# Macaron block: feed-forward, causal attention and feed-forward over two sequences

A Trainium2 kernel in raw Bass, and a series of changes to it. Each change is traced through the code, then its result is given.

The kernel runs a feed-forward pass from `x` to `x1`, causal attention per batch from `x1` to `x2`, and a second feed-forward pass from `x2` to `out`. Attention takes NT = 8 query tiles of TT = 512 tokens. In step j, `over_pairs` and the groups after it subtract the maximum from stored score blocks, form probabilities as high and low halves, and accumulate `values`, while scores for the next two steps are produced beside them. The result of tile j - 1 is finished in step j: the tensor engine's `output` writes four row blocks alternately into `ps_x[:, 0]` and `ps_x[:, 1]`, and the vector engine's `output` divides them, adds a residual loaded by the sync engine and leaves the sum to be stored. Every engine runs its own instruction stream, and counting semaphores such as `out_psum`, `x2_done`, `xr_in` and `x2_stored` order them.

## The inputs

The reference program's inputs, by name, type and shape:

~~~text
L0_attn_x: float32 [2, 4096, 256]
L0_attn_Wq: float32 [256, 256]
L0_attn_bq: float32 [256]
L0_attn_Wk: float32 [256, 256]
L0_attn_bk: float32 [256]
L0_attn_Wv: float32 [256, 256]
L0_attn_bv: float32 [256]
L0_attn_Wo: float32 [256, 256]
L0_attn_bo: float32 [256]
L0_ffn_mix_kernel: float32 [3, 256]
L0_ffn_W1: float32 [9, 256, 64]
L0_ffn_b1: float32 [9, 64]
L0_ffn_W2: float32 [9, 64, 256]
L0_ffn_b2: float32 [9, 256]
L0_ffn_Wo1: float32 [256, 64]
L0_ffn_bo1: float32 [64]
L0_ffn_Wo2: float32 [64, 9]
L0_ffn_bo2: float32 [9]
L0_ffn_gamma: float32 [256]
L0_ffn_beta: float32 [256]
~~~

## The kernel

This version passes the check below. Parts that the changes do not touch are left out, as marked.

~~~python
import concourse.bass as bass
from concourse import mybir
from contextlib import ExitStack
F32 = mybir.dt.float32
F16 = mybir.dt.float16
ALU = mybir.AluOpType
ACT = mybir.ActivationFunctionType
AX = mybir.AxisListType
P = 128
B, S, D = 2, 4096, 256
NP, DM = 9, 64
DC = D // P
TT = 512
SUB = TT // P
NTT = B * S // TT
NT = S // TT
HC = (DM + NP * DM) // P
EPS = 1e-5
XS = 64.0
WS = 64.0
QS = 32.0
BETA = 1.0 / 16
P_LOG = 8.317766166719343
MASKED = -1e30
AHEAD = 5
SETS = 7
EARLY = 5
RING = 10
def macaron(nc, x, Wq, bq, Wk, bk, Wv, bv, Wo, bo, mix, W1, b1, W2, b2, Wo1, bo1, Wo2, bo2,
            gamma, beta, out):
    x1 = nc.dram_tensor("x1_scratch", (B, S, D), F32, kind="Internal").ap()
    x2 = nc.dram_tensor("x2_scratch", (B, S, D), F32, kind="Internal").ap()
    def tiles(a):
        return a.rearrange("b (t u p) d -> (b t) p u d", u=SUB, p=P)
    x_t, x1_t, x2_t, out_t = tiles(x), tiles(x1), tiles(x2), tiles(out)
    ctx = ExitStack()
    with ctx:
        def sb(name, shape, dt=F32):
            return ctx.enter_context(nc.sbuf_tensor(name, shape, dt))
        def sem(name):
            return ctx.enter_context(nc.semaphore(name))
        def cols(a, at, n):
            return a[:, bass.ds(at, n)]
# ... lines 44 to 47 left out
            def __init__(self, tensor):
                self.tensor, self.at = tensor, 0
            def take(self, n, dt=F32):
                words = n if dt == F32 else n // 2
                part = self.tensor[:, self.at:self.at + words]
                self.at += words
                assert self.at <= self.tensor.shape[1]
                return part if dt == F32 else part.bitcast(dt)
        f1, f2 = Region(R1), Region(R2)
        NTC = S + 2
        nT = f1.take(DC * NTC)
        Ns = f1.take(SUB * D)
        N = R3[:, :]
# ... lines 61 to 76 left out
        X_AT = (RING * SUB * TT) - NT * SUB * D
        assert f1.at <= X_AT
        X = R1[:, X_AT:]
        y = f2.take(SUB * D)
        z = f2.take(SUB * D)
        xb = f2.take(SUB * D)
        a1, a2, a3 = Region(R1), Region(R2), Region(R3)
        ring = a1.take(RING * SUB * TT)
        KT_hi = a2.take(DC * S, F16)
        KT_lo = a2.take(DC * S, F16)
        KV_hi = a2.take(S // P * D, F16)
        KV_lo = a2.take(S // P * D, F16)
        q_hi = a3.take(2 * DC * TT, F16)
        q_lo = a3.take(2 * DC * TT, F16)
        pf = a3.take(2 * TT)
        p_hi = a3.take(SUB * TT, F16)
        p_lo = a3.take(SUB * TT, F16)
        U = a3.take(DC * TT)
        xr = a3.take(SUB * D)
        rows_in = [cols(X, i * SUB * D, SUB * D) for i in range(EARLY)]
        rows_in += [a3.take(SUB * D)] * (NT - EARLY)
        xr_beside = rows_in[NT - 1]
        run_max = sb("run_max", [P, TT])
        max_row = sb("max_row", [P, TT])
        max_col = sb("max_col", [P, SUB])
        rden = sb("rden", [P, SUB])
        w1_hi = sb("w1_hi", [P, DC, HC * P], F16)
        w1_lo = sb("w1_lo", [P, DC, HC * P], F16)
        w2_hi = sb("w2_hi", [P, HC, D], F16)
        w2_lo = sb("w2_lo", [P, HC, D], F16)
        wqk_hi = sb("wqk_hi", [P, DC, D], F16)
        wqk_lo = sb("wqk_lo", [P, DC, D], F16)
        wvo = sb("wvo", [P, DC, D + 8])
        wo2 = sb("wo2", [DM + 1, NP])
        b1c = sb("b1c", [P, HC])
        bo1c = sb("bo1c", [DM, 1])
        kmix = sb("kmix", [P, DC, 3])
        gamma_b = sb("gamma_b", [P, D])
        beta_b = sb("beta_b", [P, D])
        bo_b = sb("bo_b", [P, D])
# ... lines 117 to 137 left out
        PS = ctx.enter_context(nc.psum_tensor("PS", [P, 8, TT], F32))
        ps_h, ps_m, ps_o, ps_n = PS[:, 0:2, :], PS[:, 2:4, :], PS[:, 4:6, :], PS[:, 6, :]
        ps_route = PS[:, 7, 0:SUB * 16].rearrange("p (u e) -> p u e", u=SUB)[:, :, 0:NP]
        ps_oh = PS[:, 7, TT // 2:].bitcast(F16)
        ps_s, ps_u, ps_x = PS[:, 0:4, :], PS[:, 4:6, :], PS[:, 6:8, :]
        waited = sem("waited")
        weights_in, w2_cleared = sem("weights_in"), sem("w2_cleared")
# ... lines 145 to 162 left out
        o_psum, y_done, xb_done, x1_done, stored = (sem("o_psum"), sem("y_done"), sem("xb_done"), sem("x1_done"),
                                                    sem("stored"))
        a_hi, a_lo, aT_psum, aT_hi, aT_lo = sem("a_hi"), sem("a_lo"), sem("aT_psum"), sem("aT_hi"), sem("aT_lo")
        q_psum, q_hi_done, spare_free = sem("q_psum"), sem("q_hi_done"), [sem("spare_free0"), sem("spare_free1")]
        s_psum, abs_done, tri_done, max_done = sem("s_psum"), sem("abs_done"), sem("tri_done"), sem("max_done")
# ... lines 168 to 174 left out
        a_rows = [sem(f"a_rows{i}") for i in range(EARLY)]
        xr_in, x2_done, x2_stored = sem("xr_in"), sem("x2_done"), sem("x2_stored")
        block = ctx.enter_context(nc.Block())
        LOADS, ATTENTION_LOADS = 15, 8
        POOL_CONSTS = NP + 9
        def wait_apart(eng, semaphore, value):
            eng.wait_ge(semaphore, value)
            eng.sem_inc(waited, 1)
        def attention_over(eng):
            wait_apart(eng, x2_done, SUB * NTT)
        def slot(t):
            return t & (NT - 1)
        BLOCKS = SUB * NT * (NT + 1) // 2
        def within(eng, value, largest):
            if isinstance(value, int):
                return value
            return eng.snap(nc.s_assert_within(value, 0, largest, skip_runtime_bounds_check_because="loop bounds"))
        def blocks(eng, b, j, m):
            return within(eng, b * BLOCKS + 2 * (j * (j + 1)) + SUB * m, B * BLOCKS)
        def ring_at(eng, j, m):
            if isinstance(j, int) and isinstance(m, int):
                return (j * (j + 1) // 2 + m) % RING * (SUB * TT)
            return within(eng, (((j * (j + 1)) >> 1) + m) % RING * (SUB * TT), (RING - 1) * SUB * TT)
        def spare(j):
            return 2 * NT - 1 if is_int(j, NT - 1) else 2 + 2 * j
        SPARE = 2 * NT
        def has_next(j, n):
            return not isinstance(j, int) or j + n < NT
        KEYS = 3
        def has_keys(j):
            return not isinstance(j, int) or EARLY <= j + KEYS < NT
        def key_bank(t):
            return 4 if t % 2 == 0 else 0
        SPARE_BANK = 6
        def rows_wait(eng, b, t):
            if isinstance(t, int) and t < EARLY:
                eng.wait_ge(a_rows[t], b + 1)
            else:
                eng.wait_ge(a_done, b * (NT - EARLY) + t - EARLY + 1)
        def has_o(j):
            return not isinstance(j, int) or j >= 1
        def is_int(j, value):
            return isinstance(j, int) and j == value
        def rows4(a):
            return a.rearrange("p (u d) -> p u d", u=SUB)
        def dram_tile(a, i):
            return a[bass.ds(i, 1)].rearrange("a p u d -> p (a u) d")
        def over_steps(eng, step):
            for j in range(3):
                step(j)
            with eng.Fori(3, NT - 3) as j:
                step(j)
            for j in range(NT - 3, NT):
                step(j)
        def over_pairs(eng, j, pair):
            if isinstance(j, int) and j < 2:
                return
            pair(0)
            if not is_int(j, 2):
                with eng.Fori(1, j - 1) as m:
                    pair(m)
        def over_turns(eng, turn):
            for t in range(-AHEAD, 1):
                turn(t)
            with eng.Fori(1, NTT - AHEAD) as t:
                turn(t)
            for t in range(NTT - AHEAD, NTT + 1):
                turn(t)
        FIRST_SET = 2
        assert AHEAD == EARLY and FIRST_SET + EARLY == SETS
        def early(t):
            return isinstance(t, int) and t < AHEAD
        def rows_set(ph, t):
            if ph == 1 and early(t):
                return FIRST_SET + t
            return 3 if early(t) and t % 2 == 1 else 1
        def first_of(ph, t):
            k = t - (NTT - EARLY) if isinstance(t, int) else -1
            return [k] if ph == 0 and 0 <= k < EARLY else []
        def normal_rows(t):
            return cols(N, t * SUB * D, SUB * D) if early(t) else Ns
        def beside(ph, t):
            return {2: 1, 3: 2}.get(t) if ph == 1 and isinstance(t, int) else None
        def counted(ph, t):
            return ph * (NTT - EARLY) + t
        def rows_bank(t, c):
            return PS[:, 4, :] if early(t) and t < AHEAD - 1 and c == 1 else ps_n
        FOLD_STEPS = 4 + 2 * DC
        def is_tile(t):
            return not isinstance(t, int) or 0 <= t < NTT
        @block.sync
        def _(sp):
            def load(dst, src, columns=False):
                sp.dma_start(dst, src, allow_slow_non_contiguous=columns).then_inc(weights_in, 16)
# ... lines 269 to 290 left out
                def load(dst, src, columns=False):
                    sp.dma_start(dst, src, allow_slow_non_contiguous=columns).then_inc(attention_weights_in, 16)
# ... lines 293 to 299 left out
            def ffn(ph, src, dst):
                g0 = ph * NTT
                def load_rows(t):
                    at = cols(X, slot(t) * SUB * D, SUB * D)
                    if isinstance(t, int) and t <= AHEAD:
                        sp.dma_start(rows4(at), dram_tile(src, t)).then_inc(x_first[t], 16)
                        return
                    n = ph * (NTT - AHEAD - 1) + t - AHEAD - 1
                    if not is_int(n, 0):
                        wait_apart(sp, x_in, 16 * n)
                    sp.dma_start(rows4(at), dram_tile(src, t)).then_inc(x_in, 16)
                def store(t):
                    wait_apart(sp, x1_done, g0 + t + 2)
                    wait_apart(sp, stored, 16 * (g0 + t + NT))
                    sp.dma_start(dram_tile(dst, t), rows4(cols(N, slot(t) * SUB * D, SUB * D))).then_inc(stored, 16)
                for t in range(NT) if ph == 0 else range(EARLY, NT):
                    load_rows(t)
# ... lines 317 to 320 left out
                else:
                    sp.wait_ge(x2_stored, 16 * NTT + 1)
                store(0)
                load_rows(NT)
                with sp.Fori(1, NTT - NT) as t:
                    store(t)
                    load_rows(t + NT)
                if ph == 0:
                    for t in range(EARLY):
                        store(NTT - NT + t)
                        load_first(x1_t, 0, [t])
                with sp.Fori(NTT - NT + (EARLY if ph == 0 else 0), NTT) as t:
                    store(t)
            def load_first(src, i, tiles):
                for t in tiles:
                    sp.dma_start(rows4(rows_in[t]), dram_tile(src, i + t)).then_inc(f_in[t], 16)
            def attention(b):
                def load_keys(t):
                    sp.dma_start(rows4(rows_in[t]), dram_tile(x1_t, b * NT + t)).then_inc(a_in, 16)
                def load_residual(j, rows=xr):
                    s = b * NT + j
                    if rows is xr:
                        sp.wait_ge(x2_stored, 16 * (s - 1 if is_int(j, NT - 1) else s) + 1)
                    sp.dma_start(rows4(rows), dram_tile(x1_t, s)).then_inc(xr_in, 16)
                def store(j, rows=xr):
                    s = b * NT + j
                    sp.wait_ge(x2_done, SUB * s + SUB)
                    sp.dma_start(dram_tile(x2_t, s), rows4(rows)).then_inc(x2_stored, 16)
                sp.wait_ge(stored, 16 * (NTT + NT))
                sp.wait_ge(x2_stored, 16 * (b * NT) + 1)
                load_keys(EARLY)
                load_residual(0)
                store(0)
                load_residual(1)
                for t in range(EARLY + 1, NT):
                    sp.wait_ge(aT_lo, DC * (b * NT + t) + DC)
                    sp.wait_ge(a_lo, b * NT + t)
                    load_keys(t)
                    store(t - EARLY)
                    load_residual(t - EARLY + 1)
                with sp.Fori(NT - EARLY, NT - 3) as j:
                    store(j)
                    load_residual(j + 1)
                sp.wait_ge(aT_lo, DC * (b * NT + NT) + DC)
                sp.wait_ge(a_lo, b * NT + NT)
                sp.wait_ge(xr_in, 16 * (b * NT + NT - 2))
                load_residual(NT - 2, xr_beside)
                store(NT - 3)
                sp.wait_ge(xr_in, 16 * (b * NT + NT - 1))
                load_residual(NT - 1)
                first = (x1_t, (b + 1) * NT) if b + 1 < B else (x2_t, 0)
                sp.wait_ge(pv_done, blocks(sp, b, NT - 1, 0) + SUB)
                load_first(*first, range(EARLY - 1))
                store(NT - 2, xr_beside)
                sp.wait_ge(pv_done, blocks(sp, b, NT - 1, 1) + SUB)
                load_first(*first, range(EARLY - 1, EARLY))
                store(NT - 1)
            sp.sem_inc(x2_stored, 1)
            sp.sem_inc(stored, 16 * NT)
            ffn(0, x_t, x1_t)
            for b in range(B):
                attention(b)
            ffn(1, x2_t, out_t)
            sp.wait_ge(stored, 16 * (2 * NTT + NT))
        @block.gpsimd
        def _(pool):
            g = nc.gpsimd
            g.memset(th[DM:DM + 1, :], 1.0).then_inc(pool_const, 1)
            pool.wait_ge(pool_const, 1)
            g.memset(ident[:, :], 0.0).then_inc(pool_const, 1)
            g.memset(tri[:, :], 0.0).then_inc(pool_const, 1)
            g.memset(expand[:, :, :], 1.0).then_inc(pool_const, 1)
# ... lines 393 to 419 left out
            def ffn(ph):
                g0 = ph * NTT
                def result(t):
                    pool.wait_ge(z_done, g0 + t + 1)
                    g.tensor_tensor(rows4(z), rows4(z), gamma_b[:, :].unsqueeze(1).to_broadcast([P, SUB, D]),
                                    ALU.mult).then_inc(r_mid, 1)
                    pool.wait_ge(r_mid, g0 + t + 1)
                    pool.wait_ge(xb_done, g0 + t + 1)
                    g.tensor_tensor(cols(N, slot(t) * SUB * D, SUB * D), z, xb, ALU.add).then_inc(x1_done, 1)
                def turn(t):
# ... lines 430 to 435 left out
                    if is_tile(t):
                        pool.wait_ge(x1_done, g0 + t + 1)
                        g.tensor_tensor(rows4(xb), rows4(cols(X, slot(t) * SUB * D, SUB * D)),
                                        beta_b[:, :].unsqueeze(1).to_broadcast([P, SUB, D]), ALU.add)\
                            .then_inc(xb_done, 1)
# ... lines 441 to 453 left out
            def attention(b):
                def key_scale(t, i):
                    if t > EARLY:
                        pool.wait_ge(a_done, b * (NT - EARLY) + t - EARLY)
                    value = b * (NT - EARLY) + t - EARLY + 1
                    norm_scale(value, i, (a_var, a_eps, a_rstd, a_neg, a_part), scale=XS)
                    wait_apart(pool, a_part, value)
                    g.tensor_scalar(shift[:, i, :], shift[:, i, :], XS * BETA, None, ALU.add).then_inc(a_shift, 1)
                def key_low(t):
                    pool.wait_ge(a_hi, b * NT + t + 1)
                    g.tensor_tensor(cols(KV_lo, t * SUB * D, SUB * D), rows_in[t], cols(KV_hi, t * SUB * D, SUB * D),
                                    ALU.subtract).then_inc(a_lo, 1)
                pool.wait_ge(x1_done, NTT + 1)
                pool.wait_ge(pv_done, b * BLOCKS + SUB)
                for t in range(EARLY):
                    key_low(t)
                for t in range(EARLY, NT):
                    key_scale(t, FIRST_SET)
                    key_low(t)
                first_scales(b + 1, range(EARLY))
# ... lines 474 to 481 left out
            ffn(0)
            with pool.Fori(0, B) as b:
                attention(b)
            attention_over(pool)
            ffn(1)
        @block.vector
        def _(dve):
# ... lines 489 to 540 left out
            dve.sem_inc(hm_done, 2)
            dve.sem_inc(aT_lo, DC)
            dve.sem_inc(plo_done, 2)
            dve.sem_inc(spare_free[0], 1)
            dve.sem_inc(spare_free[1], 1)
            def row_sums(src, at, i, stat_done):
                for u in range(SUB):
                    ins = v.bn_stats(st[:, i, u, :], cols(src, at + u * D, D))
                ins.then_inc(stat_done, 1)
            def row_moments(i, stat_done, var_done, value):
                wait_apart(dve, stat_done, value)
                for u in range(SUB):
                    ins = v.bn_aggr(mv[:, i, u, :], st[:, i, u, :])
                ins.then_inc(var_done, 1)
# ... lines 555 to 559 left out
            def ffn(ph):
# ... lines 561 to 584 left out
                def input_moments(t):
                    row_moments(rows_set(ph, t), n_stat, n_var, counted(ph, t + 1))
# ... lines 587 to 611 left out
                def result_sums(t):
                    dve.wait_ge(y_done, 2 * (g0 + t) + 4)
                    row_sums(y, 0, 0, r_stat)
# ... lines 615 to 641 left out
                def masked_low(t, c):
                    dve.wait_ge(hhi_done, HC * (g0 + t) + c + 1)
                    v.tensor_tensor(cols(hlo, c * TT, TT), cols(hm, (c % 2) * TT, TT), cols(hhi, c * TT, TT),
                                    ALU.subtract).then_inc(hlo_done, 1)
                def turn(t):
                    second, choice, mix, normal = is_tile(t), is_tile(t + 1), is_tile(t + 2), is_tile(t - 1)
                    rows = is_tile(t + AHEAD) and not (ph == 1 and early(t + AHEAD))
                    if ph == 0 and is_int(t, -2):
                        prepare_first()
# ... lines 651 to 676 left out
                    if second:
                        masked(t, 4)
                        masked_low(t, 3)
                    if rows:
                        input_sums(t + AHEAD)
                    elif first_of(ph, t):
                        first_stats(0, first_of(ph, t))
                    if second:
                        masked_low(t, 4)
                    if rows:
                        input_moments(t + AHEAD)
                    if mix:
# ... lines 689 to 701 left out
                if ph == 1:
                    dve.wait_ge(z_done, g0 + NTT)
                    dve.wait_ge(xb_done, g0 + NTT)
                    v.tensor_tensor(rows4(z), rows4(z), gamma_b[:, :].unsqueeze(1).to_broadcast([P, SUB, D]),
                                    ALU.mult).then_inc(r_mid, 1)
                    dve.wait_ge(r_mid, g0 + NTT)
                    v.tensor_tensor(cols(N, slot(NTT - 1) * SUB * D, SUB * D), z, xb, ALU.add).then_inc(x1_done, 1)
            def attention(b):
                def key_stats(t, i):
                    n = b * (NT - EARLY) + t - EARLY
                    dve.wait_ge(a_in, 16 * n + 16)
                    if not isinstance(t, int) or t > EARLY:
                        dve.wait_ge(a_shift, n)
                    row_sums(rows_in[NT - 1], 0, i, a_stat)
                    row_moments(i, a_stat, a_var, n + 1)
                def key_rows(t):
                    rows = rows_in[t]
                    dve.wait_ge(f_scaled, b * EARLY + t + 1)
                    for u in range(SUB):
                        ins = v.tensor_scalar(cols(rows, u * D, D), cols(rows, u * D, D), key_rstd[:, t, u:u + 1],
                                              key_shift[:, t, u:u + 1], ALU.mult, ALU.add)
                    ins.then_inc(a_rows[t], 1)
                def keyT_low(t, c, bank):
                    dve.wait_ge(aT_hi, DC * (b * NT + t) + c + 1)
                    v.tensor_tensor(cols(KT_lo, c * S + t * TT, TT), PS[:, bank + c, :],
                                    cols(KT_hi, c * S + t * TT, TT), ALU.subtract).then_inc(aT_lo, 1)
                def key_lows(t):
                    for c in range(DC):
                        keyT_low(t, c, key_bank(t))
                def q_low(j, c):
                    dve.wait_ge(q_hi_done, DC * (b * NT + j) + c + 1)
                    at = (j & 1) * (DC * TT) + c * TT
                    v.scalar_tensor_tensor(out=cols(q_lo, at, TT), in0=ps_x[:, c, :], scalar=QS / (XS * WS),
                                           in1=cols(q_hi, at, TT), op0=ALU.mult, op1=ALU.subtract)\
                        .then_inc(spare_free[c], 1)
# ... lines 737 to 743 left out
                            .then_inc(tri_done, 1)
                        dve.wait_ge(tri_done, SUB * (b * NT + j) + i + 1)
                    if isinstance(m, int) and m == 0 and i == 0:
                        v.tensor_copy(run_max[:, :], cols(ring, at, TT)).then_inc(max_done, 1)
                    else:
                        dve.wait_ge(max_done, n)
                        v.tensor_tensor(run_max[:, lo:], run_max[:, lo:], cols(ring, at, TT - lo), ALU.max)\
                            .then_inc(max_done, 1)
                def shifted(i, diagonal, ring_n):
                    lo = i * P if diagonal else 0
                    at = ring_n + i * TT + lo
                    v.tensor_tensor(cols(ring, at, TT - lo), cols(ring, at, TT - lo), max_row[:, lo:], ALU.subtract)\
                        .then_inc(sub_done, 1)
                def p_low(i, diagonal, before):
                    lo = i * P if diagonal else 0
                    dve.wait_ge(phi_done, before + i + 1)
                    v.tensor_tensor(p_lo[:, i * TT + lo:(i + 1) * TT], pf[:, (i % 2) * TT + lo:(i % 2 + 1) * TT],
                                    p_hi[:, i * TT + lo:(i + 1) * TT], ALU.subtract).then_inc(plo_done, 1)
                def output(s, u, rows=xr):
                    if u == 0:
                        dve.wait_ge(xr_in, 16 * s + 16)
                    dve.wait_ge(out_psum, SUB * s + u + 1)
                    v.reciprocal(rden[:, u:u + 1], ps_x[:, u % 2, D:D + 1]).then_inc(rden_done, 1)
                    dve.wait_ge(rden_done, SUB * s + u + 1)
                    v.scalar_tensor_tensor(out=cols(rows, u * D, D), in0=ps_x[:, u % 2, 0:D],
                                           scalar=rden[:, u:u + 1], in1=cols(rows, u * D, D),
                                           op0=ALU.mult, op1=ALU.add).then_inc(x2_done, 1)
                def superblock(j, m, diagonal):
                    before, ring_m = blocks(dve, b, j, m), ring_at(dve, j, m)
                    return [(j, m, i, diagonal, before, ring_m) for i in range(SUB)]
                def one_by_one(j, m, diagonal):
                    return [[x] for x in superblock(j, m, diagonal)]
                def group(maxima, value, beside):
                    if value:
                        v_before, v_ring = blocks(dve, b, *value[:2]), ring_at(dve, *value[:2])
                    for i in range(SUB):
                        if value:
                            if i == 0 and is_int(value[1], 0):
                                dve.wait_ge(spare_free[1], b * SPARE + spare(value[0]) + 2)
                            shifted(i, value[2], v_ring)
                            if i >= 1:
                                p_low(i - 1, value[2], v_before)
                            elif not is_int(value[1], 0):
                                p_low(SUB - 1, False, v_before - SUB)
                        for maximum in maxima[i] if maxima else []:
                            score_max(*maximum)
                        beside(i)
                    if value and value[2]:
                        p_low(SUB - 1, True, v_before)
                    beside(SUB)
                def step(j):
# ... lines 795 to 798 left out
                    dve.wait_ge(maxT_psum, s + 1)
                    v.tensor_reduce(max_col[:, :], rows4(ps_x[:, 0, :]), AX.X, ALU.max).then_inc(spare_free[0], 1)
                    def first(i):
                        if is_int(j, 0) and i == SUB:
                            for c in range(DC):
                                q_low(j + 2, c)
                    def last_pair(i):
                        if has_next(j, 2):
                            if is_int(j, 1) and i in (2, 3):
                                q_low(j + 2, i - 2)
                            if not is_int(j, 1) and i < DC:
                                q_low(j + 2, i)
                        if has_keys(j) and i == 3:
                            keyT_low(j + KEYS, 0, SPARE_BANK)
                    def diagonal(i):
                        if has_keys(j) and i == 0:
                            keyT_low(j + KEYS, 1, SPARE_BANK)
                        if has_o(j) and not is_int(j, NT - 1) and i >= 1:
                            output(s - 1, i - 1)
                    def first_pair(i):
                        if is_int(j, NT - 1):
                            for u in ((), (0, 1), (2,), (3,), ())[i]:
                                output(s - 1, u, xr_beside)
                    more, nxt = has_next(j, 1), j + 1
                    def pair(m):
                        if not more:
                            maxima = []
                        elif is_int(m, 0):
                            x = superblock(nxt, 1, False)
                            maxima = [begun[2:3], [begun[3], x[0]], x[1:3], x[3:]]
                        else:
                            maxima = one_by_one(nxt, m + 1, False)
                        group(maxima, (j, m, False), first_pair if is_int(m, 0) else lambda i: None)
                    if more:
                        begun = superblock(nxt, 0, False)
                        group([[x] for x in begun[:2]] + [[], []] if late else [[x] for x in begun], None, first)
                    over_pairs(dve, j, pair)
                    if has_o(j):
                        group(one_by_one(nxt, j, False) if more else [], (j, j - 1, False), last_pair)
                    group(one_by_one(nxt, nxt, True) if more else [], (j, j, True), diagonal)
                for t in range(EARLY - 1):
# ... lines 840 to 849 left out
                for u in range(SUB):
                    output(b * NT + NT - 1, u)
                first_stats(b + 1, range(1, EARLY))
            ffn(0)
            with dve.Fori(0, B) as b:
                attention(b)
            ffn(1)
        @block.scalar
        def _(act):
# ... lines 859 to 863 left out
            def ffn(ph):
# ... lines 865 to 879 left out
                def transposed(t, c):
                    act.wait_ge(nT_psum, DC * (g0 + t) + c + 1)
                    a.activation(cols(nT, c * NTC + slot(t) * TT + 1, TT), rows_bank(t, c), ACT.Copy).then_inc(nT_done, 1)
                def keep(t):
                    if ph == 1 and is_int(t, AHEAD - 1):
                        act.wait_ge(x2_stored, 16 * NTT + 1)
                    if early(t):
                        if beside(ph, t):
# ... lines 888 to 907 left out
                def hidden(t, c):
# ... lines 909 to 913 left out
                    if not is_int(t, 0):
                        act.wait_ge(hm_done, k - HC + 3)
                    rows = slice(DM if c == 0 else 0, P)
                    a.activation(hb[rows, c * TT:(c + 1) * TT], ps_h[rows, c % 2, :], ACT.Identity,
                                 bias=b1c[rows, c:c + 1], scale=1.0 / WS).then_inc(hb_done, 1)
                def one_hot(t):
                    act.wait_ge(ohT_psum, g0 + t + 1)
                    a.activation(oh_t[:, :], ps_oh[0:NP, 0:TT], ACT.Copy).then_inc(ohT_done, 1)
                def masked_high(t, c):
                    act.wait_ge(hm_done, HC * (g0 + t) + c + 3)
                    a.activation(cols(hhi, c * TT, TT), cols(hm, (c % 2) * TT, TT), ACT.Copy).then_inc(hhi_done, 1)
# ... lines 925 to 971 left out
            def attention(b):
                def key_rows(t):
                    rows = rows_in[t if isinstance(t, int) else NT - 1]
                    first = isinstance(t, int) and t < EARLY
                    if first:
# ... lines 977 to 981 left out
                    for u in range(SUB):
                        ins = a.activation(cols(rows, u * D, D), cols(rows, u * D, D), ACT.Identity,
                                           bias=shifts[:, u:u + 1], scale=scales[:, u:u + 1])
                    ins.then_inc(done, 1)
                def key_high(t):
                    rows_wait(act, b, t)
                    a.activation(cols(KV_hi, t * SUB * D, SUB * D), rows_in[t if isinstance(t, int) else NT - 1],
                                 ACT.Copy).then_inc(a_hi, 1)
                def keyT_high(t, c, bank):
                    act.wait_ge(aT_psum, DC * (b * NT + t) + c + 1)
                    a.activation(cols(KT_hi, c * S + t * TT, TT), PS[:, bank + c, :], ACT.Copy)\
                        .then_inc(aT_hi, 1)
                def keysT_high(t):
                    for c in range(DC):
                        keyT_high(t, c, key_bank(t))
                def q_high(j, c):
                    act.wait_ge(q_psum, DC * (b * NT + j) + c + 1)
                    a.activation(cols(q_hi, (j & 1) * (DC * TT) + c * TT, TT), ps_x[:, c, :], ACT.Copy,
                                 scale=QS / (XS * WS)).then_inc(q_hi_done, 1)
                def absolute(i, diagonal, before, ring_m):
# ... lines 1002 to 1022 left out
                def group(before, score, value, beside):
                    if before:
                        p_before, p_ring = blocks(act, b, *before[:2]), ring_at(act, *before[:2])
                    if score:
                        s_before, s_ring = blocks(act, b, *score[:2]), ring_at(act, *score[:2])
                    if value:
                        v_before, v_ring = blocks(act, b, *value[:2]), ring_at(act, *value[:2])
                    for i in range(SUB):
                        if value:
                            probability(i, value[2], v_before, v_ring)
                        if before and i == 0:
                            absolute(SUB - 1, before[2], p_before, p_ring)
                        if score and i >= 1:
                            absolute(i - 1, score[2], s_before, s_ring)
                        beside(i)
                def step(j):
                    more, more2 = has_next(j, 1), has_next(j, 2)
                    def maxima():
                        act.wait_ge(maxrow_psum, b * NT + j + 1)
                        a.activation(max_row[:, :], ps_x[:, 1, :], ACT.Copy, bias=-P_LOG).then_inc(spare_free[1], 1)
                    def first(i):
                        if i == 1:
# ... lines 1045 to 1047 left out
                    def first_pair(i):
                        if more2 and i == 3:
                            for c in range(DC):
                                q_high(j + 2, c)
                        if has_keys(j) and i == 3:
                            key_rows(j + KEYS)
                    def last_pair(i):
                        if more2:
                            if is_int(j, 1) and i in (2, 3):
                                q_high(j + 2, i - 2)
                        if has_keys(j) and i == 0:
                            key_high(j + KEYS)
                        if has_keys(j) and i >= 2:
                            keyT_high(j + KEYS, i - 2, SPARE_BANK)
# ... lines 1062 to 1100 left out
        def _(pe):
            t_ = nc.tensor
            def split_product(dst, pairs, start, stop, skip=False):
# ... lines 1104 to 1110 left out
                return ins
            def transpose_rows(dst, rows, c):
                for u in range(SUB):
                    ins = t_.transpose(dst[:, u * P:(u + 1) * P], cols(rows, u * D + c * P, P), ident[:, :])
                return ins
# ... lines 1116 to 1226 left out
            def attention(b):
                def keys(t, c, bank):
                    rows_wait(pe, b, t)
                    transpose_rows(PS[:, bank + c, :], rows_in[t if isinstance(t, int) else NT - 1], c)\
                        .then_inc(aT_psum, 1)
                def keys_wait(t):
                    pe.wait_ge(aT_lo, DC * (b * NT + t) + 2 * DC)
                def query(j, k, c):
                    pe.wait_ge(spare_free[c], k + 1)
                    split_product(ps_x[:, c, :],
                                  [((wqk_hi[:, d, c * P:(c + 1) * P], wqk_lo[:, d, c * P:(c + 1) * P]),
                                    (cols(KT_hi, d * S + j * TT, TT), cols(KT_lo, d * S + j * TT, TT)))
                                   for d in range(DC)], True, True).then_inc(q_psum, 1)
# ... lines 1240 to 1247 left out
                def values(before, m, i, diagonal):
# ... lines 1249 to 1256 left out
                    ins.then_inc(pv_done, 1)
                def output(s, k, u):
                    if u == 0:
                        pe.wait_ge(u_done, s + 2)
                    if u < 2:
                        pe.wait_ge(spare_free[u], k + 1)
                    else:
                        pe.wait_ge(x2_done, SUB * s + u - 1)
                    for c in range(DC):
                        ins = t_.matmul(ps_x[:, u % 2, 0:D + 1], U[:, c * TT + u * P:c * TT + (u + 1) * P],
                                        wvo[:, c, 0:D + 1], start=c == 0, stop=c == DC - 1)
                    ins.then_inc(out_psum, 1)
                def group(score, value, beside):
                    if score:
                        s_before, q = blocks(pe, b, *score[:2]), (score[0] & 1) * (DC * TT)
                    if value:
                        v_before = blocks(pe, b, *value[:2])
                    if score and is_int(score[1], 0):
                        uses = 0 if is_int(score[0], 0) else 2 * score[0] - 1
                        for c in range(DC):
                            pe.wait_ge(spare_free[c], b * SPARE + uses + 2)
                    for i in range(SUB):
                        if score:
                            scores(s_before, score[1], i, q, score[2])
                        if value:
                            values(v_before, value[1], i, value[2])
                        beside(i)
                def step(j):
# ... lines 1285 to 1290 left out
                    for u in range(SUB):
                        ins = t_.transpose(ps_x[:, 0, u * P:(u + 1) * P], run_max[:, u * P:(u + 1) * P], ident[:, :])
                    ins.then_inc(maxT_psum, 1)
                    def max_row_back():
                        if has_o(j) and not is_int(j, 1):
                            pe.wait_ge(x2_done, SUB * s - SUB)
                        pe.wait_ge(spare_free[0], k + 2)
                        pe.wait_ge(spare_free[1], k + 1)
                        for u in range(SUB):
                            ins = t_.transpose(ps_x[:, 1, u * P:(u + 1) * P], max_col[:, u:u + 1].to_broadcast([P, P]),
                                               ident[:, :])
                        ins.then_inc(maxrow_psum, 1)
                    def first(i):
                        if i == 0:
                            max_row_back()
                        if is_int(j, 0) and i >= 2:
                            query(j + 2, k + 1, i - 2)
                    def first_pair(i):
                        if has_next(j, 2) and i < DC:
                            if i == 0:
                                keys_wait(j + 2)
                            query(j + 2, k + 1, i)
                        if is_int(j, NT - 1):
                            for u in ((2,), (3,), (), ())[i]:
                                output(s - 1, k + 1, u)
                    def last_pair(i):
                        if is_int(j, 1):
                            first_pair(i)
                        if has_keys(j) and i < DC:
                            pe.wait_ge(spare_free[i], k + 2 + int(has_next(j, 2)))
                            keys(j + KEYS, i, SPARE_BANK)
                        if i == SUB - 1 and not is_int(j, NT - 1):
                            if has_keys(j):
                                pe.wait_ge(aT_lo, DC * (b * NT + j + KEYS) + DC + 1)
                            output(s - 1, k + 1 + int(has_next(j, 2)), 0)
                    def diagonal(i):
                        if has_o(j) and i < SUB - 1 and not is_int(j, NT - 1):
                            if has_keys(j) and i == 0:
                                keys_wait(j + KEYS)
                            output(s - 1, k + 1 + int(has_next(j, 2)), i + 1)
                    if has_next(j, 1):
                        group((j + 1, 1, is_int(j, 0)), None, first)
                    else:
                        max_row_back()
                    if is_int(j, 0):
                        keys_wait(EARLY - 1)
                        pe.wait_ge(a_lo, b * NT + EARLY)
                    elif isinstance(j, int) and j >= EARLY:
                        pe.wait_ge(a_lo, b * NT + j + 1)
                    wait_apart(pe, u_done, s + 1)
                    if is_int(j, NT - 1):
                        for u in range(2):
                            output(s - 1, k + 1, u)
                    over_pairs(pe, j, lambda m: group((j + 1, m + 2, False) if has_next(j, 1) else None, (j, m, False),
                                                      first_pair if is_int(m, 0) else lambda i: None))
                    if has_o(j):
                        group((j + 1, j + 1, True) if has_next(j, 1) else None, (j, j - 1, False), last_pair)
                    group((j + 2, 0, False) if has_next(j, 2) else None, (j, j, True), diagonal)
                pe.wait_ge(y_done, 2 * NTT + 2)
                pe.wait_ge(u_done, b * NT + 1)
                for t in range(EARLY - 1):
                    if t == 1:
                        pe.wait_ge(fold_step, FOLD_STEPS)
                        pe.wait_ge(abs_done, b * BLOCKS + SUB)
                        pe.wait_ge(x2_stored, 16 * (b * NT) + 1)
                    if t >= 2:
                        keys_wait(t - 2)
                    for c in range(DC):
                        keys(t, c, key_bank(t))
                    if t in (1, 2):
                        keys_wait(t - 1)
# ... lines 1362 to 1370 left out
                for u in range(SUB):
                    output(b * NT + NT - 1, b * SPARE + SPARE, u)
            ffn(0)
            with pe.Fori(0, B) as b:
                attention(b)
            attention_over(pe)
            ffn(1)
_INS = ["L0_attn_x", "L0_attn_Wq", "L0_attn_bq", "L0_attn_Wk", "L0_attn_bk", "L0_attn_Wv", "L0_attn_bv", "L0_attn_Wo",
        "L0_attn_bo", "L0_ffn_mix_kernel", "L0_ffn_W1", "L0_ffn_b1", "L0_ffn_W2", "L0_ffn_b2", "L0_ffn_Wo1",
        "L0_ffn_bo1", "L0_ffn_Wo2", "L0_ffn_bo2", "L0_ffn_gamma", "L0_ffn_beta"]
def kernel(**inputs):
    import numpy as _np
    import concourse.bacc as _bacc
    from concourse.bass_utils import run_bass_kernel_spmd as _run
    nc = _bacc.Bacc("TRN2", target_bir_lowering=False, num_devices=1)
    arrays, args = {}, []
    for name in _INS:
        a = _np.ascontiguousarray(inputs[name])
        arrays[f"in_{name}"] = a
        args.append(nc.dram_tensor(f"in_{name}", a.shape, mybir.dt.from_np(a.dtype), kind="ExternalInput").ap())
    out = nc.dram_tensor("out_0", (B, S, D), F32, kind="ExternalOutput").ap()
# ... lines 1392 to 1395 left out
~~~

## The check

Each version is built for the chip and then run in the instruction-level simulator with its race detector on. The run must end, and the outputs must be finite and agree with the reference within bounds. A version can fail by a data race (a PSUM bank conflict among them), a semaphore race, a deadlock, NaN or inf, wrong values, a read of memory that it has not written, or a refusal by the build. The simulator fills memory that was never written with NaN and refuses most reads of bytes that still belong to an earlier tile.

## Change 1, to the kernel above

~~~diff
--- before.py
+++ after.py
@@ -1311,7 +1311,7 @@
                                 keys_wait(j + 2)
                             query(j + 2, k + 1, i)
                         if is_int(j, NT - 1):
-                            for u in ((2,), (3,), (), ())[i]:
+                            for u in ((0, 1), (2,), (3,), ())[i]:
                                 output(s - 1, k + 1, u)
                     def last_pair(i):
                         if is_int(j, 1):
~~~

In the last step of a batch, the tensor engine's `first_pair` now also calls `output` for rows 0 and 1, and the calls ahead of `over_pairs` stay. Two things are to be checked: whether `out_psum` rises exactly once for each `output` the vector engine performs, and whether `ps_x[:, u % 2]` is rewritten only after the vector engine's `output` has read the earlier result.

Ahead of `over_pairs` the tensor engine already runs `output(s - 1, k + 1, u)` for u = 0 and 1 when j is NT - 1. `first_pair` adds u = 0, 1, 2 and 3, so `.then_inc(out_psum, 1)` fires six times for one tile. The vector engine calls `output` four times and waits for `SUB * s + u + 1`. Its waits for rows 2 and 3 are thus met by the repeated rows 0 and 1, which is one fault.

The banks are hit sooner, since that surplus count comes only when a repeated product ends. The original row 0 lands in `ps_x[:, 0, 0:D + 1]` and releases `v.reciprocal(rden[:, u:u + 1], ps_x[:, u % 2, D:D + 1])`. The repeated row 0 waits for the same `u_done` value and for `spare_free[0]` at the same k + 1, both already reached. The `x2_done` wait covers only u = 2 and 3. Nothing orders the repeated matmul after that reciprocal, and the Trainium skill's PSUM page says a TensorE write and a VectorE read on one bank and quadrant collide.

Verdict: it fails with a data race.

Result: the version failed with a data race.

~~~text
PsumBankConflict: PSUM bank conflict (core 0): PE WRITE(PS) and the earlier DVE READ(PS) both use PSUM bank 6, partitions 0-31, and nothing orders them: the earlier instruction is DVE instruction #1223 and engine PE is only synchronized with DVE instructions through #1222. Two engines may not access one 2048-byte PSUM bank within the same 32-partition quadrant at the same time, reads included and whether or not their bytes overlap (here partitions 0-127 on DVE and 0-127 on PE): the bank is one single-ported RAM per partition and the hardware does not arbitrate. On trn2 the NEFF runs to completion and NRT reports TRAINIUM_NC_ERROR_TYPE_PSUM_COLLISION (NRT_EXEC_COMPLETED_WITH_ERR, code 1004), a colliding read can return corrupted data and a colliding Activation or DVE write is mostly dropped; measured for every pairing of a PE write, an Activation read or write and a DVE read or write in one block, clean across quadrants and across banks. Order the two with a semaphore wait, or put them on different banks. (neuron-cc's scheduler fences such pairs, in a pass concourse does not run; Tile serializes the accesses to each PSUM bank.)
[cut]
~~~

## Change 2, to the kernel above

~~~diff
--- before.py
+++ after.py
@@ -371,7 +371,8 @@
                 first = (x1_t, (b + 1) * NT) if b + 1 < B else (x2_t, 0)
                 sp.wait_ge(pv_done, blocks(sp, b, NT - 1, 0) + SUB)
                 load_first(*first, range(EARLY - 1))
-                store(NT - 2, xr_beside)
+                store(NT - 2)
+                load_residual(NT - 1)
                 sp.wait_ge(pv_done, blocks(sp, b, NT - 1, 1) + SUB)
                 load_first(*first, range(EARLY - 1, EARLY))
                 store(NT - 1)
~~~

The sync engine now stores tile NT - 2 from `xr` instead of `xr_beside`, then calls `load_residual(NT - 1)` again beside the existing earlier call. Two things are to be checked: whether `store(NT - 2)` reads the buffer into which the vector engine's `output` wrote that tile, and whether `xr_in` rises by 16 exactly once per tile that the vector engine's `output` waits for.

In the last step the vector engine calls `output(s - 1, u, xr_beside)`, so the sums of tile NT - 2 stand in `xr_beside`. `store(NT - 2)` takes the default `rows=xr`, a different slice of R3. Earlier in the sync queue, `load_residual(NT - 1)` started a DMA that fills `xr` with the residual of tile NT - 1. The store waits only for `x2_done` at `SUB * s + SUB`. Those rows waited for `xr_in` at `16 * s + 16`, which the load of tile NT - 2 satisfies. No wait ahead of the store covers the load of tile NT - 1, so the store reads `xr` while that load may still be writing it. Sharing the sync queue does not help: the Trainium skill's DMA page says a later DMA can read stale bytes on the same queue.

The second `load_residual(NT - 1)` is a further fault. Its `x2_stored` threshold of `16 * (s - 1) + 1` is already met, so it does not wait for the new store, and `xr_in` gets nine increments of 16 a batch against eight tiles. It stands behind the store, so the unordered read is met first. Even unraced, the bytes stored would not be tile NT - 2.

Verdict: it fails with a data race.

Result: the version failed with a data race.

~~~text
RaceCondition: Single-core race (core 0)
READ(R3) without proper synchronization with prior op WRITE(R3) that updates xr_in to 128, but this READ only waited on xr_in >= 112. Both are SDMA packets (numbered per (queue, engine) ring, over the whole run, in the order their producers registered them): prior is packets on HWDGE queue of SP (qSPDynamicHW) engines 0,1,2,3,4,5,6,7,8,9,10,11,12,13,14,15 (#76 on engine 0); current is packets on HWDGE queue of SP (qSPDynamicHW) engines 0,1,2,3,4,5,6,7,8,9,10,11,12,13,14,15 (#81 on engine 0): same ring (engine 0), but no packet from #76 up to (not including) #81 carries DMB, and a bit on the la [cut]
[cut]
~~~

## Change 3, to the kernel above

~~~diff
--- before.py
+++ after.py
@@ -817,7 +817,7 @@
                             output(s - 1, i - 1)
                     def first_pair(i):
                         if is_int(j, NT - 1):
-                            for u in ((), (0, 1), (2,), (3,), ())[i]:
+                            for u in ((0, 1), (), (2,), (3,), ())[i]:
                                 output(s - 1, u, xr_beside)
                     more, nxt = has_next(j, 1), j + 1
                     def pair(m):
@@ -1311,7 +1311,7 @@
                                 keys_wait(j + 2)
                             query(j + 2, k + 1, i)
                         if is_int(j, NT - 1):
-                            for u in ((2,), (3,), (), ())[i]:
+                            for u in ((), (2,), (3,), ())[i]:
                                 output(s - 1, k + 1, u)
                     def last_pair(i):
                         if is_int(j, 1):
~~~

In the last step the vector engine performs `output` for rows 0 and 1 at block 0 instead of block 1, and the tensor engine issues rows 2 and 3 one block later. Two things are to be checked: whether the vector engine issues each `p_low` that `values` needs before waiting on `out_psum`, and whether `ps_x[:, u % 2]` is read before rows 2 and 3 overwrite it.

The tensor engine issues rows 0 and 1 ahead of `over_pairs`, before any values of the last step, so the vector engine's waits at i = 0 need no `p_low` of this step. Its first group then runs values 0, values 1, row 2, values 2, row 3, values 3. The vector engine issues `p_low(0)` at i = 1 and `p_low(1)` at i = 2, and only then waits for row 2, which needs values 0 and 1. At i = 3 it issues `p_low(2)` before it waits for row 3, which needs values 2. `out_psum` rises four times for four `output` calls.

Row 2 goes to `ps_x[:, 0]` and row 3 to `ps_x[:, 1]`. For u = 2 and 3 the tensor engine waits for `x2_done` at `SUB * s + u - 1`, which is `SUB * s + 1` and `SUB * s + 2`. Those counts come from the `scalar_tensor_tensor` of rows 0 and 1, the last read of each result, and each of these waits for `rden_done` from its own reciprocal. Each result is therefore read in full before its bank is rewritten, and both vector calls stand at i = 0, ahead of every wait for rows 2 and 3.

Verdict: it passes the check.

Result: the version passed the check.
